# A change to a kernel

A Trainium2 kernel in Tile for eight cores. Each change is traced through the code before it is run; then its result is given, and at the end why.

## The inputs

From the reference program:

~~~python
kernel_name = 'mk_macaron_d1_jaxref_r8_d34b66'
~~~

The reference program's inputs, by name, type and shape, before any split over the cores:

~~~text
L0_attn_hidden_states: bfloat16 [1, 2048, 512]
L0_attn_Wq: bfloat16 [4096, 512]
L0_attn_Wk: bfloat16 [1024, 512]
L0_attn_Wv: bfloat16 [1024, 512]
L0_attn_Wo: bfloat16 [512, 4096]
L0_attn_Wg: bfloat16 [4096, 512]
L0_attn_Win: bfloat16 [32, 512]
L0_attn_dt_bias: bfloat16 [32]
L0_attn_A_log_bias: bfloat16 [32]
L0_attn_gnorm_w: bfloat16 [128]
L0_ffn_router_weight: bfloat16 [64, 512]
L0_ffn_router_bias: bfloat16 [64]
L0_ffn_expert_bias: bfloat16 [64, 512]
~~~

## The kernel

This version passes the check below.

~~~python
import numpy as np
import ml_dtypes
import concourse.bass as bass
import concourse.tile as tile
from concourse import mybir
BF = mybir.dt.bfloat16
F32 = mybir.dt.float32
ACT = mybir.ActivationFunctionType
ALU = mybir.AluOpType
PSUM = bass.MemoryType.PSUM
DRAM = bass.MemoryType.DRAM
GROUPS = [list(range(8))]
CORES = ("core_a", "core_b", "hbm")
P = 128
HID = 512
L = 2048
NCH = 16
NH = 4
from concourse.libnrt import PhysicalAddress
from concourse.replica_groups import get_dma_mask_from_physical
PHYS = {p.to_logical(): p for p in map(PhysicalAddress.from_phys, range(128))}
def input_shard_spec():
    return {
        "L0_attn_Wq": (CORES, None),
        "L0_attn_Wk": (CORES, None),
        "L0_attn_Wv": (CORES, None),
        "L0_attn_Wg": (CORES, None),
        "L0_attn_Win": (CORES, None),
        "L0_attn_dt_bias": (CORES,),
        "L0_attn_A_log_bias": (CORES,),
        "L0_attn_Wo": (None, CORES),
    }
def _tables():
    inv = 1.0 / 10000.0 ** (np.arange(0, P, 2, dtype=np.float32) / P)
    ang = np.arange(L, dtype=np.float32)[None, :] * inv.astype(np.float32)[:, None]
    cos = np.concatenate([np.cos(ang), np.cos(ang)], 0)
    sin = np.concatenate([-np.sin(ang), np.sin(ang)], 0)
    idx = np.arange(P)
    b16 = lambda a: np.ascontiguousarray(a.astype(ml_dtypes.bfloat16))
    sel = np.zeros((P, 8, P), np.float32)
    for n in range(8):
        for s in range(8):
            for t in range(16):
                sel[s * 16 + t, n, n * 16 + t] = 1.0
    return dict(
        cs=b16(np.stack([cos, sin], 1)),
        ident=b16(np.eye(P)),
        ident32=np.eye(P, dtype=np.float32),
        ones=b16(np.full((P, P), 1.0 / P)),
        sel=b16(sel),
        tri=(idx[:, None] <= idx[None, :]).astype(np.float32),
        one32=np.ones((P, P), np.float32),
        mask=np.where(idx[None, :] >= idx[:, None], 0.0, -1e30).astype(np.float32),
    )
def kernel(tc: tile.TileContext, ins: dict, outs: list) -> None:
    from contextlib import ExitStack
    nc = tc.nc
    out = outs[0]
    x_d = ins["L0_attn_hidden_states"]
    with ExitStack() as es:
        const = es.enter_context(tc.tile_pool(name="const", bufs=1))
        big = es.enter_context(tc.tile_pool(name="big", bufs=1))
        work = es.enter_context(tc.tile_pool(name="work", bufs=2))
        small = es.enter_context(tc.tile_pool(name="small", bufs=4))
        psum = es.enter_context(tc.tile_pool(name="psum", bufs=1, space=PSUM))
        dram = es.enter_context(tc.tile_pool(name="dram", bufs=1, space=DRAM))
        def pst(tag, bufs, shape=(P, 512), dt=F32):
            return psum.tile(list(shape), dt, name="ps_" + tag, tag=tag, bufs=bufs)
        ET = mybir.EngineType
        es.enter_context(
            tc.manual_schedule(engines={ET.Activation, ET.PE, ET.DVE, ET.Pool, ET.SP})
        )
        nc.scalar.preload_act_table_set("natural_log_exp_and_others")
        pid = nc.sync.partition_id()
        xv = x_d.rearrange("o (a n r t) h -> (o r) a n t h", a=2, n=8, r=8, t=16)
        xb = []
        for a in range(2):
            t = big.tile([P, HID], BF, name=f"xb{a}", tag="vw", bufs=7)
            nc.sync.dma_start(
                out=t[:],
                in_=xv[bass.ds(pid, 1), a].rearrange("o n t h -> (o n) t h"),
            )
            xb.append(t)
        tab = _tables()
        def load_const(name, dt, q):
            arr = tab[name]
            d = nc.inline_tensor(arr, name=f"c_{name}")
            t = const.tile(list(arr.shape), dt, name=name)
            q.dma_start(out=t[:], in_=d[:])
            return t
        def load_in(name, shape, src, q=nc.sync):
            t = const.tile(shape, BF, name=name)
            q.dma_start(out=t[:], in_=src)
            return t
        def load_w(key, rows):
            nt = rows // P
            tag = {"Wq": "ktok", "Wg": "vtok", "Wo": "gate", "Wv": "vw", "Wk": "vw"}[key]
            t = big.tile([P, nt, HID], BF, name="raw_" + key, tag=tag, bufs={"gate": 4, "vw": 7}.get(tag, 1))
            nc.sync.dma_start(
                out=t[:], in_=ins["L0_attn_" + key].rearrange("(a p) h -> p a h", p=P)
            )
            return t
        ident = load_const("ident", BF, nc.gpsimd)
        rw = load_in("rw", [64, HID], ins["L0_ffn_router_weight"][:, :], nc.scalar)
        rbB = load_in("rbB", [P, 64], ins["L0_ffn_router_bias"][:].partition_broadcast(P))
        eb_raw = load_in("eb_raw", [64, HID], ins["L0_ffn_expert_bias"][:, :])
        eb = const.tile([64, HID], BF, name="eb")
        wv = load_w("Wv", 128)
        win = load_in("raw_Win", [NH, HID], ins["L0_attn_Win"][:, :])
        wk = load_w("Wk", 128)
        wq = load_w("Wq", 512)
        wg = load_w("Wg", 512)
        gw = load_in("gw", [P, 1], ins["L0_attn_gnorm_w"][:].unsqueeze(1))
        alog = load_in("alog", [P, NH], ins["L0_attn_A_log_bias"][:].partition_broadcast(P))
        dtb = load_in("dtb", [P, NH], ins["L0_attn_dt_bias"][:].partition_broadcast(P))
        wo = load_w("Wo", 512)
        tri = load_const("tri", F32, nc.gpsimd)
        one32 = load_const("one32", F32, nc.gpsimd)
        ident32 = load_const("ident32", F32, nc.gpsimd)
        ones = load_const("ones", BF, nc.gpsimd)
        mask = load_const("mask", F32, nc.gpsimd)
        nc.gpsimd.tensor_scalar(eb[:], eb_raw[:], 0.5, None, op0=ALU.mult)
        eps = const.tile([P, 1], F32, name="eps")
        nc.vector.memset(eps[:], 1e-5)
        sl = lambda i: slice(i * P, (i + 1) * P)
        rot = [0]
        def alt(shape=(P, 512), dt=F32):
            tags = [("y", 2), ("s", 1), ("c", 1), ("ss", 1), ("y", 2), ("o", 1)]
            t = tags[rot[0] % 6]
            rot[0] += 1
            return pst(t[0], t[1], shape, dt)
        rwT = const.tile([P, 4, 64], BF, name="rwT")
        rwT32 = const.tile([P, 4, 64], F32, name="rwT32")
        nws = const.tile([P, 64], F32, name="nws")
        id2 = const.tile([P, 64], BF, name="id2")
        neg1 = const.tile([P, P], BF, name="neg1")
        nc.vector.memset(neg1[:], -1.0)
        def w_r():
            pt = alt((P, 4, 64), BF)
            for kt in range(4):
                nc.tensor.transpose(pt[:, kt, :], rw[:, sl(kt)], ident[:64, :64])
            nc.scalar.copy(rwT[:], pt[:])
        def w_r2():
            pn = alt((P, 64))
            for kt in range(4):
                nc.tensor.matmul(
                    pn[:], neg1[:], rwT[:, kt, :], start=kt == 0, stop=kt == 3
                )
            nc.scalar.copy(nws[:], pn[:])
        def ln_stats(src, n=P):
            st = small.tile([P, 6], F32, name="st", tag="st")
            nc.vector.bn_stats(st[:n], src)
            mv = small.tile([P, 2], F32, name="mv", tag="mv")
            nc.vector.bn_aggr(mv[:n], st[:n])
            yield 0
            rs = small.tile([P, 1], F32, name="rs", tag="rs")
            nc.scalar.activation(rs[:n], mv[:n, 1:2], ACT.Ln, bias=eps[:n])
            nc.scalar.activation(rs[:n], rs[:n], ACT.Exp, scale=-0.5)
            return mv, rs
        def normed_T(src, mv, rs, dst, n=P):
            h = work.tile([P, HID], BF, name="h", tag="h")
            nc.vector.tensor_scalar(
                h[:n], src, mv[:n, 0:1], rs[:n], op0=ALU.subtract, op1=ALU.mult
            )
            yield 0
            p = pst("proj", 2, (P, 4, P), BF)
            for kt in range(4):
                nc.tensor.transpose(p[:, kt, :n], h[:n, sl(kt)], ident[:n, :n])
            nc.scalar.copy(
                dst.rearrange("p s k f -> p k s f"),
                p[:].rearrange("p k (s f) -> p k s f", s=2),
            )
        def ffn_steps(src, dst, n=P, ps=None, slow=False, pT=None, centre=False, xtag=None):
            lo = src.dtype == BF
            centre = centre or lo
            pj = ps or (lambda shape=(P, 512), dt=F32: pst("proj", 2, shape, dt))
            p = pT or (alt((P, 4, P), BF) if lo else pj((P, 4, P)))
            idt = ident if lo else ident32
            if pT is None:
                for kt in range(4):
                    nc.tensor.transpose(p[:, kt, :n], src[:, sl(kt)], idt[:n, :n])
            xT = work.tile([P, 4, P], BF if lo else F32, name="xT", tag="xT" if lo else "x2T", bufs=2 if lo else 1)
            nc.scalar.copy(xT[:, :, :n], p[:, :, :n])
            yield 0
            mv, rs = yield from ln_stats(src, n)
            if ps:
                ngm = small.tile([P, 1], F32, name="ngm", tag="ngm")
                nc.vector.tensor_scalar(ngm[:n], mv[:n, 0:1], -1.0, None, op0=ALU.mult)
                xc = work.tile([P, HID], F32, name="xc", tag="lt", bufs=1)
                nc.scalar.activation(xc[:n], src, ACT.Identity, bias=ngm[:n])
            elif centre and not lo:
                xc = work.tile([P, HID], F32, name="xc", tag="lt", bufs=1)
                nc.gpsimd.tensor_scalar(xc[:n], src, mv[:n, 0:1], None, op0=ALU.subtract)
            yield 0
            pl = (alt if lo else pj)((P, 64))
            wt = rwT if lo else rwT32
            for kt in range(4):
                nc.tensor.matmul(
                    pl[:n], xT[:, kt, :n], wt[:, kt, :], start=kt == 0, stop=kt == 3
                )
            yield 1
            lg = small.tile([P, 64], F32, name="lg", tag="lg", bufs=2)
            if lo:
                nc.vector.scalar_tensor_tensor(
                    lg[:n], nws[:n], mv[:n, 0:1], pl[:n], op0=ALU.mult, op1=ALU.add
                )
            nc.vector.scalar_tensor_tensor(
                lg[:n], lg[:n] if lo else pl[:n], rs[:n], rbB[:n], op0=ALU.mult, op1=ALU.add
            )
            m8 = small.tile([P, 8], F32, name="m8", tag="m8")
            nc.vector.max(m8[:n], lg[:n])
            nm = small.tile([P, 1], F32, name="nm", tag="nm")
            nc.vector.tensor_scalar(nm[:n], m8[:n, 0:1], -1.0, None, op0=ALU.mult)
            if slow:
                yield 0
            if lo:
                xc = work.tile([P, HID], F32, name="xc", tag=xtag, bufs=1)
                nc.vector.tensor_scalar(xc[:n], src, mv[:n, 0:1], None, op0=ALU.subtract)
            ex = small.tile([P, 64], F32, name="ex", tag="ex", bufs=2)
            z = small.tile([P, 1], F32, name="z", tag="z")
            if ps:
                nc.scalar.activation(ex[:n], lg[:n], ACT.Exp, bias=nm[:n])
                ez = small.tile([P, 64], F32, name="ez", tag="ez")
                nc.scalar.activation(ez[:n], lg[:n], ACT.Exp, bias=nm[:n], accum_out=z[:n])
            else:
                nc.scalar.activation(ex[:n], lg[:n], ACT.Exp, bias=nm[:n], accum_out=z[:n])
            yield 1
            w = small.tile([P, 64], BF, name="w", tag="w")
            ws = small.tile([P, 1], F32, name="ws", tag="ws")
            nc.vector.scalar_tensor_tensor(
                w[:n], lg[:n], m8[:n, 7:8], ex[:n], op0=ALU.is_ge, op1=ALU.mult,
                accum_out=ws[:n],
            )
            if slow:
                yield 0
            pw = pj((64, P), BF)
            nc.tensor.transpose(pw[:, :n], w[:n], ident[:n, :n])
            s2 = small.tile([P, 1], F32, name="s2", tag="s2")
            nc.vector.reciprocal(s2[:n], z[:n])
            u = small.tile([P, 1], F32, name="u", tag="u")
            nc.vector.scalar_tensor_tensor(
                u[:n], ws[:n], s2[:n], rs[:n], op0=ALU.mult, op1=ALU.mult
            )
            yield 0
            wT = small.tile([64, P], BF, name="wT", tag="wT")
            nc.vector.tensor_copy(wT[:, :n], pw[:, :n])
            yield 0
            halves = (slice(0, 256), slice(256, HID)) if ps else (slice(0, HID),)
            pms = []
            for f in halves:
                pm = pj((P, f.stop - f.start))
                pms.append(pm)
                nc.tensor.matmul(pm[:n], wT[:, :n], eb[:, f], start=True, stop=True)
            t = work.tile([P, HID], F32, name="t", tag="fft", bufs=2)
            if not (ps or centre):
                c = small.tile([P, 1], F32, name="c", tag="c")
                nc.vector.tensor_scalar(
                    c[:n], mv[:n, 0:1], u[:n], -0.5, op0=ALU.mult, op1=ALU.mult
                )
            nc.vector.tensor_scalar(u[:n], u[:n], 0.5, 1.0, op0=ALU.mult, op1=ALU.add)
            if not (ps or centre):
                nc.vector.tensor_scalar(
                    t[:n], src, u[:n], c[:n], op0=ALU.mult, op1=ALU.add
                )
            else:
                if ps:
                    yield 0
                f = halves[0]
                nc.vector.tensor_scalar(
                    t[:n, f], xc[:n, f], u[:n], mv[:n, 0:1], op0=ALU.mult, op1=ALU.add
                )
                for f in halves[1:]:
                    nc.scalar.activation(
                        t[:n, f], xc[:n, f], ACT.Identity, bias=mv[:n, 0:1], scale=u[:n]
                    )
            yield 1
            for pm, f in zip(pms, halves):
                nc.vector.scalar_tensor_tensor(
                    dst[:, f], pm[:n], s2[:n], t[:n, f], op0=ALU.mult, op1=ALU.add
                )
        def exchange(cc, k, dst, src, pattern, repeat):
            kw = dict(repeat=pattern) if repeat else dict(rearrange=pattern)
            inc = cc.remote_dma_broadcast_einops(dst, src, remote_sem=cc.sems[k], **kw)
            cc.wait_inc(cc.sems[k], inc, acquire=[dst])
        evs = [big.tile([P, 2, 8, 4, 64], BF, name=f"ev{a}", tag=f"ev{a}") for a in range(2)]
        every = [big.tile([P, 4, 8, P], BF, name=f"hc{a}", tag=f"hc{a}") for a in range(2)]
        x1 = [big.tile([P, HID], F32, name=f"x1_{a}") for a in range(2)]
        cc1 = es.enter_context(ExitStack())
        ccg = cc1.enter_context(
            tc.collective(replica_groups=GROUPS, shared_outs=[e[:] for e in evs], sems=4)
        )
        def pre(a):
            t = x1[a]
            yield from ffn_steps(xb[a][:], t[:], xtag=("lt", "tmp")[a])
            mv, rs = yield from ln_stats(t[:])
            yield 1
            hn = work.tile([P, 2, 4, 64], BF, name="hn", tag="hn")
            yield from normed_T(t[:], mv, rs, hn[:])
            incs = [
                ccg.remote_dma_broadcast_einops(
                    evs[a][:, i],
                    hn[:, i],
                    remote_sem=ccg.sems[2 * a + i],
                    repeat="R p k f -> S p R k f",
                )
                for i in range(2)
            ]
            for i in range(2):
                ccg.wait_inc(ccg.sems[2 * a + i], incs[i], acquire=[evs[a][:, i]])
            yield 1
        def wT4(dst, srcs, scale=None):
            p = alt((P, 4, P), BF)
            for i, s in enumerate(srcs):
                nc.tensor.transpose(p[:, i, :], s, ident[:])
            if scale is None:
                nc.scalar.copy(dst, p[:])
            else:
                nc.scalar.activation(dst, p[:], ACT.Copy, scale=scale)
        wvT = const.tile([P, 4, 132], BF, name="wvT")
        wkT = const.tile([P, 4, P], BF, name="wkT")
        wgT = const.tile([P, NH, 4, P], BF, name="wgT")
        wqT = const.tile([P, NH, 4, P], BF, name="wqT")
        woT = const.tile([P, NH, HID], BF, name="woT")
        gw32 = const.tile([P, 1], F32, name="gw32")
        nA = const.tile([P, NH], F32, name="nA")
        def w_v():
            wT4(wvT[:, :, 0:P], [wv[:, 0, sl(k)] for k in range(4)])
            pw_ = alt((P, 4, NH), BF)
            for kt in range(4):
                nc.tensor.transpose(pw_[:, kt, :], win[:, sl(kt)], ident[:NH, :NH])
            nc.scalar.copy(wvT[:, :, P : P + NH], pw_[:])
        def w_k():
            wT4(wkT[:], [wk[:, 0, sl(k)] for k in range(4)])
        def w_g(h):
            wT4(wgT[:, h], [wg[:, h, sl(k)] for k in range(4)])
        def w_q(h):
            wT4(wqT[:, h], [wq[:, h, sl(k)] for k in range(4)])
        def w_o(h):
            wT4(
                woT[:, h, :].rearrange("p (a b) -> p a b", a=4),
                [wo[:, k, sl(h)] for k in range(4)],
                gw32[:],
            )
        def hcopy(a):
            for i in range(2):
                for kt in range(4):
                    nc.vector.tensor_copy(
                        every[a][:, kt, 4 * i : 4 * i + 4].rearrange(
                            "p n (r t) -> p n r t", r=8
                        ),
                        evs[a][:, i, :, kt, :].rearrange("p r (n t) -> p n r t", n=4),
                    )
        recv = [big.tile([P, 8, HID], BF, name=f"recv{a}") for a in range(2)]
        gate, qT, qe, vw, dec = {}, {}, {}, {}, {}
        ktok = big.tile([P, NCH, P], BF, name="ktok", tag="ktok")
        vtok = big.tile([P, NCH, P], BF, name="vtok", tag="vtok")
        bcol = big.tile([P, NCH, NH], F32, name="bcol")
        cdec = big.tile([P, NCH, NH], F32, name="cdec")
        wcol = big.tile([P, NCH, NH], F32, name="wcol")
        def grp(g, kt):
            return evs[g // 2][:, g % 2, :, kt, :].rearrange(
                "p r (n t) -> p n r t", n=4
            )
        zt = small.tile([P, NCH, NH], F32, name="zt", tag="zt", bufs=1)
        def v_dt(n2):
            p = alt((P, 2, 256))
            c0 = n2 * 2
            for j in range(2):
                for kt in range(4):
                    nc.tensor.matmul(
                        p[:, j, 0:132],
                        every[c0 // 8][:, kt, c0 % 8 + j, :],
                        wvT[:, kt, :],
                        start=kt == 0,
                        stop=kt == 3,
                    )
            nc.scalar.copy(vtok[:, c0 : c0 + 2, :], p[:, :, 0:P])
            nc.vector.tensor_tensor(
                zt[:, c0 : c0 + 2, :],
                p[:, :, P : P + NH],
                dtb[:].unsqueeze(1).broadcast_to([P, 2, NH]),
                op=ALU.add,
            )
        def dt_chain():
            W = NCH * NH
            s32 = lambda nm: small.tile([P, NCH, NH], F32, name=nm, tag=nm, bufs=1)
            fl = lambda t: t[:].rearrange("p a b -> p (a b)")
            na = s32("na")
            nc.vector.scalar_tensor_tensor(
                na[:], zt[:], -1.0, zt[:], op0=ALU.mult, op1=ALU.min
            )
            nc.scalar.activation(na[:], na[:], ACT.Exp)
            nc.scalar.activation(na[:], na[:], ACT.Ln, bias=1.0)
            dt = s32("dt")
            nc.vector.scalar_tensor_tensor(
                dt[:], zt[:], 0.0, na[:], op0=ALU.max, op1=ALU.add
            )
            g = s32("g")
            nc.vector.tensor_tensor(
                g[:], dt[:], nA[:].unsqueeze(1).broadcast_to([P, NCH, NH]), op=ALU.mult
            )
            nc.vector.tensor_scalar(dt[:], dt[:], 1e-18, None, op0=ALU.max)
            yield
            pg = alt((P, 2, W))
            nc.tensor.matmul(pg[:, 0, :], tri[:], fl(g), start=True, stop=True)
            nc.tensor.matmul(pg[:, 1, :], one32[:], fl(g), start=True, stop=True)
            Gc = s32("Gc")
            nc.vector.tensor_copy(fl(Gc), pg[:, 0, :])
            nc.scalar.activation(dt[:], dt[:], ACT.Ln)
            nc.scalar.activation(fl(cdec), pg[:, 1, :], ACT.Exp)
            yield
            pr = alt((W, P))
            nc.tensor.transpose(pr[:], fl(Gc), ident32[:])
            grow = small.tile([W, P], F32, name="grow", tag="grow", bufs=1)
            nc.vector.tensor_copy(grow[:], pr[:])
            erow = small.tile([W, P], BF, name="erow", tag="erow", bufs=1)
            nc.scalar.activation(erow[:], pr[:], ACT.Exp)
            nc.gpsimd.dma_start(out=gd[:], in_=grow[:])
            nc.gpsimd.dma_start(out=ed[:], in_=erow[:])
            nc.vector.tensor_tensor(bcol[:], dt[:], Gc[:], op=ALU.subtract)
            wl = s32("wl")
            nc.vector.tensor_tensor(fl(wl), pg[:, 1, :], fl(bcol), op=ALU.add)
            nc.scalar.activation(wcol[:], wl[:], ACT.Exp)
        gd = dram.tile([NCH * NH, P], F32, name="gd")
        ed = dram.tile([NCH * NH, P], BF, name="ed")
        def fetch(pair, which, store, q=nc.sync):
            if pair >= NCH // 2:
                return
            src = (gd, ed)[which]
            rs = slice(pair * 8, pair * 8 + 8)
            t = work.tile(
                [P, 8 * P], (F32, BF)[which], name=("Gb", "eGb")[which], tag=("Gb", "eGb")[which]
            )
            q.dma_start(
                out=t[:], in_=src[rs, :].rearrange("a b -> (a b)").partition_broadcast(P)
            )
            store[pair] = t[:].rearrange("p (n h i) -> p n h i", n=2, h=NH)
        def gate_mm(g, h, early=True):
            if g not in gate:
                gate[g] = big.tile([P, NH, 512], BF, name="gate", tag="gate", bufs=4)
            p = alt() if early else pst("proj", 2)
            for kt in range(4):
                nc.tensor.matmul(
                    p[:], wgT[:, h, kt, :], grp(g, kt), start=kt == 0, stop=kt == 3
                )
            sg = work.tile([P, 512], F32, name="sg", tag=("lt", "tmp")[h % 2], bufs=1)
            nc.scalar.activation(sg[:], p[:], ACT.Tanh, scale=0.5)
            return g, h, p, sg
        def gate_mul(g, h, p, sg):
            nc.vector.scalar_tensor_tensor(
                gate[g][:, h, :], sg[:], 1.0, p[:], op0=ALU.add, op1=ALU.mult
            )
        def gate_unit(g, h):
            gate_mul(*gate_mm(g, h))
        def qk_unit(g, h, early=False):
            if g not in qT:
                qT[g] = big.tile([P, NH + 1, 512], BF, name="qT", tag="qT", bufs=3)
            raw = work.tile([P, 512], BF, name="raw", tag="raw", bufs=4)
            sw = work.tile([P, 512], BF, name="sw", tag="sw", bufs=4)
            p = alt() if early else pst("proj", 2)
            for kt in range(4):
                w = wkT[:, kt, :] if h == 4 else wqT[:, h, kt, :]
                nc.tensor.matmul(p[:], w, grp(g, kt), start=kt == 0, stop=kt == 3)
            nc.scalar.copy(raw[:], p[:])
            nc.sync.dma_start(out=sw[0:64], in_=raw[64:128])
            nc.sync.dma_start(out=sw[64:128], in_=raw[0:64])
            return g, h, raw, sw
        def rope(unit):
            g, h, raw, sw = unit
            gs = slice(g * 512, (g + 1) * 512)
            nc.vector.tensor_tensor(raw[:], raw[:], cs_t[:, 0, gs], op=ALU.mult)
            nc.vector.tensor_tensor(sw[:], sw[:], cs_t[:, 1, gs], op=ALU.mult)
            nc.vector.tensor_tensor(qT[g][:, h, :], raw[:], sw[:], op=ALU.add)
        def k_transpose(g):
            p = pst("proj", 2, (P, 4, P), BF)
            for j in range(4):
                nc.tensor.transpose(p[:, j, :], qT[g][:, NH, sl(j)], ident[:])
            nc.vector.tensor_copy(ktok[:, g * 4 : g * 4 + 4, :], p[:])
        Gbs, eGbs, gms = {}, {}, {}
        def p_gm(c):
            if c >= NCH:
                return
            gm = work.tile([P, NH, P], F32, name="gm", tag="gm")
            nc.gpsimd.tensor_tensor(
                gm[:],
                Gbs[c // 2][:, c % 2],
                mask[:].unsqueeze(1).broadcast_to([P, NH, P]),
                op=ALU.add,
            )
            gms[c] = gm
        def a_dec(c):
            if c >= NCH:
                return
            gm = gms.pop(c)
            dec[c] = big.tile([P, NH, P], BF, name="dec", tag="dec", bufs=5)
            for h in range(NH):
                nc.scalar.activation(
                    dec[c][:, h, :], gm[:, h, :], ACT.Exp, bias=bcol[:, c, h : h + 1]
                )
        def p_vw(c):
            if c >= NCH - 1:
                return
            vw[c] = big.tile([P, NH, P], BF, name="vw", tag="vw", bufs=7)
            nc.gpsimd.tensor_tensor(
                vw[c][:],
                vtok[:, c, :].unsqueeze(1).broadcast_to([P, NH, P]),
                wcol[:, c, :].unsqueeze(2).broadcast_to([P, NH, P]),
                op=ALU.mult,
            )
        def p_qe(c):
            if c >= NCH:
                return
            if c > 0:
                qe[c] = big.tile([P, NH, P], BF, name="qe", tag="qe", bufs=3)
                (nc.gpsimd if c >= 13 else nc.vector).tensor_tensor(
                    qe[c][:],
                    qT[c // 4][:, 0:NH, sl(c % 4)],
                    eGbs[c // 2][:, c % 2],
                    op=ALU.mult,
                )
        state = {}
        def t_scores(c):
            if c >= NCH:
                return
            cs = sl(c % 4)
            qt = qT[c // 4]
            ps = pst(*(("s", 1) if c else ("proj", 2)), (P, NH, P))
            nc.tensor.matmul(ps[:], qt[:, NH, cs], qt[:, 0:NH, cs], start=True, stop=True)
            state["s", c] = ps
        def v_sd(c):
            if c >= NCH:
                return
            sd = work.tile([P, NH, P], BF, name="sd", tag="sd")
            nc.vector.tensor_tensor(sd[:], state.pop(("s", c))[:], dec[c][:], op=ALU.mult)
            state["sd", c] = sd
        def t_y(c):
            py = pst("y", 2, (P, NH, P))
            nc.tensor.matmul(
                py[:], vtok[:, c, :], state.pop(("sd", c))[:], start=True, stop=c == 0
            )
            if c > 0:
                sb = state["S"]
                for h in range(NH):
                    nc.tensor.matmul(
                        py[:, h, :], sb[:, h, :], qe[c][:, h, :], start=False, stop=h == NH - 1
                    )
            state["py", c] = py
        def t_cs(c):
            if c >= NCH - 1:
                return
            pc = pst("c", 1, (P, NH, P))
            nc.tensor.matmul(pc[:], ktok[:, c, :], vw[c][:], start=True, stop=True)
            state["pc"] = pc
        def p_S(c):
            if c >= NCH - 1 or c == 0:
                return
            tmp = work.tile([P, NH, P], F32, name="tmp", tag="tmp", bufs=1)
            nc.gpsimd.tensor_tensor(
                tmp[:],
                state["S"][:],
                cdec[:, c, :].unsqueeze(2).broadcast_to([P, NH, P]),
                op=ALU.mult,
            )
            state["tmp"] = tmp
        def v_S(c):
            if c >= NCH - 1:
                return
            pc = state.pop("pc")
            sb = work.tile([P, NH, P], BF, name="sb", tag="sb")
            if c == 0:
                nc.vector.tensor_copy(sb[:], pc[:])
            else:
                nc.vector.tensor_tensor(sb[:], pc[:], state.pop("tmp")[:], op=ALU.add)
            state["S"] = sb
        def a_sq(c):
            sq = work.tile([P, NH, P], BF, name="sq", tag="sq")
            nc.scalar.activation(sq[:], state["py", c][:], ACT.Square)
            state["sq", c] = sq
        def v_yg(c):
            yg = work.tile([P, NH, P], BF, name="yg", tag="yg", bufs=3)
            nc.vector.tensor_tensor(
                yg[:], state.pop(("py", c))[:], gate[c // 4][:, :, sl(c % 4)], op=ALU.mult
            )
            state["yg", c] = yg
        def t_ss(c):
            pss = pst("ss", 1, (P, NH, P))
            nc.tensor.matmul(
                pss[:], ones[:], state.pop(("sq", c))[:], start=True, stop=True
            )
            state["ss", c] = pss
        def a_ln(c):
            lt = work.tile([P, NH, P], F32, name="lt", tag="lt", bufs=1)
            nc.scalar.activation(lt[:], state.pop(("ss", c))[:], ACT.Ln, bias=eps[:])
            state["lt", c] = lt
        def a_rr(c):
            lt = state.pop(("lt", c))
            rr = work.tile([P, NH, P], BF, name="rr", tag="rr")
            nc.scalar.activation(rr[:], lt[:], ACT.Exp, scale=-0.5)
            state["rr", c] = rr
        def v_yn(c):
            if c < 0:
                return
            yg = state["yg", c]
            rr = state.pop(("rr", c))
            for f in (slice(0, 2), slice(2, 4)) if c == NCH - 1 else (slice(0, 4),):
                nc.vector.tensor_tensor(yg[:, f], yg[:, f], rr[:, f], op=ALU.mult)
        def t_o(c):
            if c < 0:
                return
            yg = state.pop(("yg", c))
            po = pst({NCH - 1: "c", NCH - 2: "s"}.get(c, "o"), 1)
            for h in range(NH):
                nc.tensor.matmul(
                    po[:], yg[:, h, :], woT[:, h, :], start=h == 0, stop=h == NH - 1
                )
            state["po", c] = po
        def a_ob(c):
            if c < 0:
                return
            if c % 2 == 0 and c < NCH - 2:
                state["o"] = work.tile([P, 2, HID], BF, name="ob", tag="ob")
            nc.scalar.copy(state["o"][:, c % 2, :], state.pop(("po", c))[:])
        def send(c, lone=False):
            if c < 0 or (c % 2 == 0 and not lone):
                return
            n = c % 8
            lo = n if lone else n - 1
            exchange(
                cc,
                c - 6 if lone else c // 2,
                recv[c // 8][:, lo : n + 1, :],
                state["o"][:, lo % 2 : n % 2 + 1, :],
                "R (S t) c f -> S (R t) c f",
                False,
            )
        ov = out.rearrange("o (a n r t) h -> (o a) n t r h", a=2, n=8, r=8, t=16)
        def finish_steps(a, n0, n1, res, k, ps=None, off=0, brk=(1, 3, 5, 7)):
            np_ = (n1 - n0) * 16
            pT = None
            if ps:
                pa = ps()
                nc.tensor.matmul(
                    pa[:np_], id2[:, off:], res, start=True, stop=False,
                    skip_group_check=True,
                )
                pT = ps((P, 4, P))
                for kt in range(4):
                    nc.tensor.matmul(
                        pT[:, kt, :np_],
                        res[:, sl(kt)],
                        id2[:, off:],
                        start=kt == 0,
                        stop=False,
                        skip_group_check=True,
                    )
                yield 0
            else:
                pa = pst("proj", 2)
            new = []
            for n in range(n0, n1):
                nc.tensor.matmul(
                    pa[:np_],
                    sel[:, n - n0, :np_],
                    recv[a][:, n, :],
                    start=n == n0 and not ps,
                    stop=n == n1 - 1,
                    skip_group_check=bool(ps),
                )
                new.append(n)
                if n not in brk:
                    continue
                if ps:
                    for m in new:
                        for kt in range(4):
                            nc.tensor.matmul(
                                pT[:, kt, :np_],
                                recv[a][:, m, sl(kt)],
                                sel[:, m - n0, :np_],
                                start=False,
                                stop=m == n1 - 1 and kt == 3,
                                skip_group_check=True,
                            )
                new = []
                yield 0
            if ps:
                x2 = pa
            else:
                x2 = work.tile([P, HID], F32, name="x2", tag="x2", bufs=2)
                nc.vector.tensor_tensor(x2[:np_], pa[:np_], res, op=ALU.add)
            yield 1
            ob = work.tile([P, HID], BF, name="fo", tag="fo", bufs=2)
            yield from ffn_steps(x2[:np_], ob[:np_], np_, ps, k == 0, pT, k == 1)
            yield 0
            if k in (0, 1, 2):
                parts = (slice(0, 256), slice(256, HID)) if ps else (slice(0, HID),)
                for arm in tc.SwitchCoreId([mybir.EngineType.Pool, mybir.EngineType.SP], n=128):
                    mine, root = arm.logical % 8, PHYS[arm.logical - arm.logical % 8]
                    for i, f in enumerate(parts):
                        cc.remote_dma(
                            fin[a][n0 * 16 : n1 * 16, mine, f],
                            ob[:np_, f],
                            remote_sem=cc.sems[10 + k + i],
                            pid=root.pnc,
                            routing_id=root.rid,
                            dma_engine_mask=get_dma_mask_from_physical(arm.pa.phys, root.phys),
                        )
                    if mine == 0:
                        inc = 0
                        for r in range(8):
                            peer = PHYS[arm.logical + r]
                            inc += bin(get_dma_mask_from_physical(peer.phys, root.phys)).count("1")
                        for i, f in enumerate(parts):
                            cc.wait_inc(cc.sems[10 + k + i], inc, acquire=[fin[a][n0 * 16 : n1 * 16, :, f]])
                        for n in range(n0, n1):
                            nc.sync.dma_start(out=ov[a, n], in_=fin[a][n * 16 : (n + 1) * 16])
                yield 1
                return
            for i, f in enumerate((slice(0, 256), slice(256, HID)) if ps else (slice(0, HID),)):
                exchange(
                    cc, 10 + k + i, fin[a][n0 * 16 : n1 * 16, :, f], ob[:np_, f],
                    "R p f -> S p R f", True,
                )
            yield 1
            for n in range(n0, n1):
                if (k == 0 and n in (2, 5)) or (k == 1 and n == 3):
                    yield 1
                q = (nc.sync, nc.scalar, nc.gpsimd)[0 if k == 2 or n < (2, 3)[k] else 2]
                q.dma_start(out=ov[a, n], in_=fin[a][n * 16 : (n + 1) * 16])
            yield 1
        pend = []
        def U(g, h):
            pend.append(qk_unit(g, h, True))
        def R():
            if pend:
                rope(pend.pop(0))
        gates = [(g, h) for g in range(4) for h in range(NH)]
        def ng(n=1):
            for _ in range(n):
                gate_unit(*gates.pop(0))
        def warm():
            p = pst("proj", 2)
            nc.tensor.matmul(
                p[:], ident[:], wkT[:].rearrange("p a b -> p (a b)"), start=True, stop=True
            )
        held = {}
        G_ = dict(A=pre(0), B=pre(1))
        W_ = dict(r=w_r, n=w_r2, v=w_v, k=w_k)
        for w_ in """
            r A1 n A2 A3 A4 B1 B2 A5 B3 A6 A7 A8 v k Q0 A9 Q1 B4 D D A10 E0 E1 A11 A12 c B5
            q2 D D B6 B7 q3 B8 g0 g1 B9 B10 U4 g2 U0 B11 B12 h g3
        """.split():
            if w_[0] in "AB":
                next(G_[w_[0]], None)
            elif w_[0] == "q":
                w_q(int(w_[1]))
            elif w_[0] == "g":
                w_g(int(w_[1]))
            elif w_[0] == "D":
                warm()
            elif w_[0] == "U":
                U(0, int(w_[1]))
            elif w_[0] == "Q":
                n = int(w_[1])
                qp = alt((P, 4, P), BF)
                for i in range(4):
                    nc.tensor.transpose(qp[:, i, :], wq[:, n, sl(i)], ident[:])
                held[n] = qp
            elif w_[0] == "E":
                n = int(w_[1])
                nc.scalar.copy(wqT[:, n], held.pop(n)[:])
            elif w_ == "c":
                cs_t = load_const("cs", BF, nc.gpsimd)
            elif w_[0] == "h":
                hcopy(0)
            else:
                W_[w_]()
        nc.gpsimd.tensor_tensor(id2[:], ident[:, :64], ident[:, 64:], op=ALU.add)
        nc.gpsimd.tensor_scalar(nws[:], nws[:], 1.0 / HID, None, op0=ALU.mult)
        nc.gpsimd.tensor_tensor(
            rwT32[:], rwT[:], nws[:].unsqueeze(1).to_broadcast([P, 4, 64]), op=ALU.add
        )
        nc.vector.tensor_scalar(gw32[:], gw[:], 0.5, None, op0=ALU.mult)
        nc.scalar.activation(nA[:], alog[:], ACT.Exp)
        nc.vector.tensor_scalar(nA[:], nA[:], -1.0, None, op0=ALU.mult)
        cc1.close()
        for n2 in range(4):
            v_dt(n2)
        U(0, 1)
        U(0, 2)
        hcopy(1)
        R()
        for n2 in range(4, 8):
            v_dt(n2)
        sel = load_const("sel", BF, nc.sync)
        fin = [
            big.tile([P, 8, HID], BF, name=f"fin{a}", tag=f"hc{a}") for a in range(2)
        ]
        cc = es.enter_context(
            tc.collective(
                replica_groups=GROUPS,
                shared_outs=[t[:] for t in recv + fin],
                sems=14,
            )
        )
        va = dt_chain()
        next(va)
        U(0, 3)
        w_o(0)
        w_o(1)
        w_o(2)
        next(va)
        R()
        U(1, 4)
        list(va)
        w_o(3)
        R()
        U(1, 0)
        R()
        fetch(0, 0, Gbs, nc.gpsimd)
        fetch(0, 1, eGbs, nc.gpsimd)
        U(1, 1)
        R()
        U(1, 2)
        R()
        U(1, 3)
        R()
        nc.scalar.preload_act_table_set("exp_and_others")
        p_gm(0)
        p_gm(1)
        ng(1)
        ng(1)
        k_transpose(0)
        fetch(1, 0, Gbs)
        fetch(1, 1, eGbs)
        ng(1)
        R()
        ng(2)
        a_dec(0)
        ng(1)
        R()
        a_dec(1)
        ng(1)
        R()
        p_gm(2)
        p_qe(0)
        p_qe(1)
        p_gm(3)
        fetch(2, 0, Gbs)
        fetch(2, 1, eGbs)
        p_vw(0)
        p_vw(1)
        ng(1)
        R()
        k_transpose(1)
        U(2, 4)
        ng(1)
        a_dec(2)
        p_gm(4)
        p_vw(2)
        ng(2)
        a_dec(3)
        p_gm(5)
        p_vw(3)
        fetch(3, 0, Gbs)
        R()
        ng(2)
        a_dec(4)
        p_vw(4)
        p_vw(5)
        ng(2)
        t_scores(0)
        v_sd(0)
        ng(1)
        nc.scalar.preload_act_table_set("natural_log_exp_and_others")
        U(2, 0)
        units = [(2, 1), (2, 2), (2, 3)] + [(3, h) for h in (4, 0, 1, 2, 3)]
        fa = finish_steps(0, 0, 8, x1[0][:], 0)
        fa_at = {(8, 0): 1, (8, 1): 1, (9, 1): 1, (10, 0): 1, (10, 1): 1, (11, 0): 2,
                 (11, 1): 1, (12, 2): 1, (12, 0): 1, (12, 1): 1, (13, 0): 1, (13, 1): 1, (14, 0): 1,
                 }
        def fa_step(c, i):
            for _ in range(fa_at.get((c, i), 0)):
                next(fa, None)
        done_k = [2]
        def split_x1():
            xs = work.tile([P, 2, HID], BF, name="xs", tag="gm")
            nc.gpsimd.tensor_copy(xs[64:128, 0], x1[1][64:128])
            nc.gpsimd.tensor_tensor(
                xs[64:128, 1], x1[1][64:128], xs[64:128, 0], op=ALU.subtract
            )
            nc.sync.dma_start(out=xs[0:64, 0], in_=xs[64:128, 1])
            return xs
        for c in range(NCH - 1):
            t_y(c)
            t_scores(c + 1)
            t_cs(c)
            fa_step(c, 2)
            t_o(c - 2)
            p_S(c)
            a_sq(c)
            a_dec(c + 5)
            v_sd(c + 1)
            v_S(c)
            v_yn(c - 1)
            fa_step(c, 0)
            t_ss(c)
            a_ob(c - 2)
            a_ln(c)
            if c < NCH - 2:
                a_rr(c)
            v_yg(c)
            if pend:
                u = pend.pop(0)
                rope(u)
                if u[1] == 4:
                    done_k.append(u[0])
            if units:
                u = units.pop(0)
                pend.append(qk_unit(*u))
            if done_k and c % 4 == 2:
                k_transpose(done_k.pop(0))
            p_qe(c + 2)
            p_vw(c + 6)
            p_gm(c + 6)
            send(c - 2, c >= 14)
            if c % 2 == 0:
                if c:
                    fetch(c // 2 + 2, 1, eGbs)
                fetch(c // 2 + 4, 0, Gbs)
            fa_step(c, 1)
            if c == NCH - 6:
                xs = split_x1()
        ptags = [0]
        def palt(shape=(P, 512), dt=F32):
            t = [("s", 1), ("y", 2), ("c", 1), ("y", 2), ("ss", 1)][ptags[0] % 5]
            ptags[0] += 1
            return pst(t[0], t[1], shape, dt)
        fc = finish_steps(1, 5, 8, xs[:, 0], 2, palt, 16, (5, 6, 7))
        ops = dict(y=t_y, sq=a_sq, rr=a_rr, ss=t_ss, ln=a_ln, o=t_o, yn=v_yn, yg=v_yg)
        for w_ in """
            y15 sq15 rr14 A Bi B ss15 ln15 rr15 A A B B o13 yn14 B b13 B o14 yg15 yn15 B b14 B o15 A C1 B b15 A B C2 B B C3 B B A C3 C4 C5 C6 C7 C8 C9 C10 B C11 C12 C13 C14 C15 B C16
        """.split():
            name = w_.rstrip("0123456789")
            n = int(w_[len(name) :] or 0)
            if w_ == "Bi":
                fb = finish_steps(1, 0, 5, x1[1][0:80], 1, brk=(1, 3, 4))
            elif name == "A":
                next(fa, None)
            elif name == "B":
                next(fb, None)
            elif name == "C":
                next(fc, None)
            elif name == "b":
                if n == 14:
                    state["o"] = work.tile([P, 2, HID], BF, name="ob", tag="ob")
                a_ob(n)
                send(n, True)
            else:
                ops[name](n)
        list(fb)
        list(fc)
~~~

## The check

Each version is built for the chip and then run in the instruction-level simulator with its race detector on. The run must end, and the outputs must be finite and agree with the reference within bounds. A version can fail by a data race, a semaphore race, a deadlock, NaN or inf, wrong values, a read of memory that it has not written, or a refusal by the build. The simulator fills memory that was never written with NaN and refuses most reads of bytes that still belong to an earlier tile. Tile gives a tile its slot at its first write; tiles of one tag take their slots in the order in which the code first writes them, while other ready work may be reordered; a deadlock over slots is found when the kernel is built.

## Change 1, to the kernel above

~~~diff
--- before.py
+++ after.py
@@ -938,7 +938,7 @@
         fc = finish_steps(1, 5, 8, xs[:, 0], 2, palt, 16, (5, 6, 7))
         ops = dict(y=t_y, sq=a_sq, rr=a_rr, ss=t_ss, ln=a_ln, o=t_o, yn=v_yn, yg=v_yg)
         for w_ in """
-            y15 sq15 rr14 A Bi B ss15 ln15 rr15 A A B B o13 yn14 B b13 B o14 yg15 yn15 B b14 B o15 A C1 B b15 A B C2 B B C3 B B A C3 C4 C5 C6 C7 C8 C9 C10 B C11 C12 C13 C14 C15 B C16
+            y15 sq15 rr14 A Bi B ss15 ln15 rr15 A A B B o13 yn14 B b13 o14 yg15 yn15 b14 o15 B A C1 b15 B A B C2 B C3 C3 C4 B C5 C6 C7 B C8 C9 C10 B C11 C12 C13 C14 C15 B C16 B A
         """.split():
             name = w_.rstrip("0123456789")
             n = int(w_[len(name) :] or 0)
~~~

### Trace

1. There is one hunk, the token string of the tail loop. It moves `B`, `b14`, `o14`, `o15`, `b15`, `A` and the `C` tokens. It touches the order of `fa`, `fb` and `fc`, the PSUM tags s/y/c/ss/proj, the work tags `lt`, `x2T`, `fft` and `tmp`, and the sends on sems 7–13. No new operand or name appears.

2. `fa` count. `fa_at` sums to 2+1+2+3+3+2+1 = 14 steps before the tail. By its yields, step 15 is `pms`/`t`, 16 the final add, 17 the send and 18 the return. Both strings run `A`, then `A A` in the same early place, which are steps 15, 16 and 17. The later `A` tokens only exhaust it (`next(fa, None)`), so moving them changes nothing.

3. `fb` steps, with k=1 and brk (1,3,4): B1 n=0,1; B2 n=2,3; B3 n=4; B4 the `x2` add; B5 transposes and `xT`; B6 stats; B7 `rs` and `xc`; B8 `pl`; B9 `lg`, `ex`; B10 `w`, `pw`; B11 `wT`; B12 `pms` and `t`; B13 the final add; B14 the send.

4. `fc` steps, with k=2, `ps=palt` and brk (5,6,7): 1 `pa`/`pT` seeds; 2–4 n=5,6,7; 5 `x2 = pa`; 6 `xT`; 7 stats; 8 `rs`, `ngm`, `xc`; 9 `pl`; 10 `lg`, `ex`, `ez`; 11 `w`, `pw`; 12 `wT`; 13 `pms`, `u`; 14 the `t` halves; 15 the add; 16 the send. `C3` occurs twice in both strings, so token `C4` is step 5, `C7` is step 8 and `C15` is step 16.

5. New order, numbered. B1–B4 are done by `yn14 B`. Then b13 o14 yg15 yn15 b14 o15 B5, fc1, b15 B6, A, B7, fc2, B8, fc3 fc4 fc5 B9, fc6 fc7 fc8 B10, fc9 fc10 fc11 B11, fc12 to fc16 B12, fc17 B13. B14 falls to `list(fb)`. In the old string B8 followed fc1, B9 preceded fc2, B10 and B11 followed it, and B12 and B13 came after fc3. There B12 stood before fc8.

6. Do the PSUM slots still turn over? `po14` sits in "s", and `b14` reads it before fc1 writes `pa` there. `po15` sits in "c", and `b15` reads it before fc9's `pl` takes "c". `py15` is read by `yg15` ahead of fc1's `pT` in "y". These are in order.

7. Is `recv[1]` received before it is read? fc2 reads n=5 after b13's `wait_inc`; fc3 and fc4 read n=6 and 7 after b14 and b15. `acquire=[dst]` covers each slice.

8. Tag `lt`, bufs=1: who holds it when? `a_ln(15)` writes it and `a_rr(15)` reads it early. B7 takes the branch `elif centre and not lo`, since `finish_steps` passes `k == 1` as `centre`: `xc = work.tile([P, HID], F32, name="xc", tag="lt", bufs=1)`, written by `nc.gpsimd.tensor_scalar(xc[:n], ...)`. Its only reader is B12: `nc.vector.tensor_scalar(t[:n, f], xc[:n, f], u[:n], ...)`.
fc8 takes `if ps:`, again tag "lt", bufs=1, and writes with `nc.scalar.activation(xc[:n], src, ACT.Identity, bias=ngm[:n])`. This second tile needs the one slot, which becomes free only after B12. B12 is now traced after fc16.

9. Can B12 run ahead of fc8? `tc.manual_schedule(engines={ET.Activation, ET.PE, ET.DVE, ET.Pool, ET.SP})` names every engine involved, so each appears to keep the written order; its body is not printed. The Trainium skill's PSUM page calls the ScalarE and VectorE queues strict FIFO.
ScalarE stops at fc8's `xc`. Behind it stands fc10's `nc.scalar.activation(ex[:n], ...)`. On VectorE, fc11's `w` multiply reads that `ex`, and fc14 reads fc8's `xc`; both stand ahead of B12. VectorE therefore waits for ScalarE, which waits for a release that only the later VectorE instruction gives. The cycle is closed inside one core and does not depend on timing.

10. Remaining places. `x2T` (bufs=1): B5's `xT` is last read by B8's matmuls, before fc6, so it closes. The swapped sends (fc on sems 12 and 13, then fb on 11) use different semaphores, and all cores issue them in the same order, so no cross-core cycle arises from that.

11. The forecast rests on step 8: two live `xc` tiles in the single `lt` slot, with the first one's reader queued behind the second one's dependants. This should be met at the build as a slot deadlock, before any value is computed. No other fault was found that could precede it.

Verdict before the run: it deadlocks (chance of passing: 3 in 100).

### Result

The version deadlocked.

~~~text
concourse.bass_interp.DeadlockException: Deadlock detected!
Tile xc_2164 (needed by I-2165, InstActivation from kernel.py::190) is waiting for a slot of tag 'lt' of pool 'work' (bufs=1); all of that tag's slots are held by xc_2121.
If the tiles on a line above must be live at the same time, raise bufs= for their tag or give some of them another tag.
Core 0, ins I-2188, InstActivation from kernel.py::222 deadlocked waiting for instruction I-2165, InstActivation from kernel.py::190 to start in instruction I-2188
Core 0, ins I-2190, InstActivation from kernel.py::224 deadlocked waiting for instruction I-2188, InstActivation from kernel.py::222 to start in instruction I-2190
Core 0, ins I-2193, InstTensorScalarPtr from kernel.py::230 deadlocked waiting for instruction I-2188, InstActivation from kernel.py::222 to complete in instruction I-2193
Core 0, ins I-2195, InstMatmult from kernel.py::237 deadlocked waiting for instruction I-2193, InstTensorScalarPtr from kernel.py::230 to complete in instruction I-2195
Core 0, ins I-2197, InstReciprocal from kernel.py::239 deadlocked waiting for instruction I-2190, InstActivation from kernel.py::224 to complete in instruction I-2197
Core 0, ins I-2197, InstReciprocal from kernel.py::239 deadlocked waiting for instruction I-2193, InstTensorScalarPtr from kernel.py::230 to start in instruction I-2197
Core 0, ins I-2199, InstTensorScalarPtr from kernel.py::241 deadlocked waiting for instruction I-2193, InstTensorScalarPtr from kernel.py::230 to complete in instruction I-2199
Core 0, ins I-2199, InstTensorScalarPtr from kernel.py::241 deadlocked waiting for instruction I-2197, InstReciprocal from kernel.py::239 to complete in instruction I-2199
Core 0, ins I-2201, InstTensorCopy from kernel.py::246 deadlocked waiting for instruction I-2199, InstTensorScalarPtr from kernel.py::241 to start in instruction I-2201
Core 0, ins I-2203, InstTensorCopy from kernels/ti
~~~

## Trying a fix

Step 8 found this: `xc_2164`, written by I-2165 (kernel.py::190), is `fc`'s tile, and `xc_2121`, holding the one `lt` slot, is `fb`'s. I-2188, `ex`, is step 9's queue. The message is cut. `fc` needs another slot; `tmp`, idle after `v_S(14)`, keeps the new order.

~~~diff
--- before.py
+++ after.py
@@ -187,5 +187,5 @@
                 ngm = small.tile([P, 1], F32, name="ngm", tag="ngm")
                 nc.vector.tensor_scalar(ngm[:n], mv[:n, 0:1], -1.0, None, op0=ALU.mult)
-                xc = work.tile([P, HID], F32, name="xc", tag="lt", bufs=1)
+                xc = work.tile([P, HID], F32, name="xc", tag="tmp", bufs=1)
                 nc.scalar.activation(xc[:n], src, ACT.Identity, bias=ngm[:n])
             elif centre and not lo:
~~~

The last earlier tile of `tmp` is read by `v_S(14)`, before the tail, so `fc`'s `xc` finds that slot free while `fb`'s stays in `lt` until B12. Both are 2 KiB per partition, so no space is added. `x2T` passes from B8 to fc6; `fft`, `fo`, `lg` and `ex` never need a third live tile; the PSUM tags turn over in written order. What remains is a fault in the swapped sends, which use separate semaphores and ranges of `fin`. Chance of passing: 90 in 100.

The patched version passed the check.

The run confirms that `fc`'s `xc` in `tmp` lets the new token string finish with correct outputs; the patched version was not run on a chip. For the check, the patch cures the fault: both `xc` tiles can be live at once. It gives up no part of the new order. Moving the tenth, eleventh and twelfth `B` ahead of `C7`, so that step B12 precedes fc8, is another place to mend, at the cost of part of that order; it was not run.

## Why change 1 failed

The deciding rule is that a slot stays held until its tile's last reader, so where the next tile must wait for that slot, as here with `bufs=1`, that reader may not be queued behind instructions that depend on the next tile. It comes from `bufs=1` and the message; the "to start" lines show the queue order. Before the change, the twelfth `B` stood ahead of the second `C3`, hence ahead of `C7`, and that order protected the shared `lt` slot.

On a chip. The build stops while the instructions are being ordered, so no program exists and nothing reaches a chip.

The trace in hindsight. The forecast of the deadlock was right. Steps 8 and 9 decided it: the step counts, the single `lt` slot and the ScalarE-to-VectorE chain recount correctly and match the message.

Step 1 is loose in listing `tmp` among the tags touched: nothing in the tail string of the failing version uses it, which is what left its slot free for the patch.

Step 9 rested on the unprinted body of `manual_schedule`; the message's chain, as far as it is printed, bears out that the written order held here. The message is cut before B12, so B12's place behind that chain comes from the token string. Step 10's closing of the swapped sends was not reached in the failing version. The patched version keeps `fc`'s sends ahead of `fb`'s and passed, which bears it out. The trace named no second fault, and none showed.

To carry over. When a reordering of two interleaved generators changes which step comes first, list each tag that both write and count the tiles live at once against its `bufs`. Where a new tile must wait for a slot, check that the last reader of the tile that holds it does not wait, by data or by its place in an engine's queue, for the new tile's first write or for anything behind that write.
